# A change to a kernel

A Trainium2 kernel in Tile for eight cores. Each change is traced through the code before it is run; then its result is given, and at the end why.

## The reference

~~~python
import numpy as np
import jax
import jax.numpy as jnp
def _softmax(x, axis=-1):
    return jax.nn.softmax(x, axis=axis)
def _gelu(x):
    return jax.nn.gelu(x, approximate=True)
def _silu(x):
    return jax.nn.silu(x)
def _sigmoid(x):
    return jax.nn.sigmoid(x)
def _layernorm(x, axis=-1, eps=1e-05):
    m = jnp.mean(x, axis=axis, keepdims=True)
    v = jnp.var(x, axis=axis, keepdims=True)
    return (x - m) / jnp.sqrt(v + eps)
def _scatter_add(tgt, idx, src, axis=0):
    return tgt.at[idx].add(src)
def _segment_sum(src, seg, n):
    return jax.ops.segment_sum(src, seg, n)
kernel_name = 'mk_macaron_d1_jaxref_r4_12f82f'
def setup_float32(seed: int=0):
    np.random.seed(seed)
    _w = jnp.asarray
    def _L0_attn_setup():
        import jax, jax.numpy as jnp
        import numpy as np
        import math
        B, T, E, H = (4, 512, 256, 16)
        D = E // H
        rng = jax.random.key(0)
        k1, k2, k3, k4, k5 = jax.random.split(rng, 5)
        scale_w = 1.0 / math.sqrt(E)
        return {'query': jax.random.normal(k1, (B, T, E), jnp.float32), 'key': jax.random.normal(k2, (B, T, E), jnp.float32), 'value': jax.random.normal(k3, (B, T, E), jnp.float32), 'in_proj_weight': jax.random.normal(k4, (3 * E, E), jnp.float32) * scale_w, 'out_proj_weight': jax.random.normal(k5, (E, E), jnp.float32) * scale_w}
    _L0_attn_in = _L0_attn_setup()
    def _L0_ffn_setup():
        import jax, jax.numpy as jnp
        import numpy as np
        E = 8
        K = 2
        D = 256
        B, N = (4, 1024)
        DC = 128
        key = jax.random.key(0)
        ks = jax.random.split(key, 6)
        x = jax.random.normal(ks[0], (B, N, D), jnp.float32)
        cond = jax.random.normal(ks[1], (B, N, DC), jnp.float32)
        mask = jnp.ones((B, N), jnp.float32)
        W_shared = jax.random.normal(ks[2], (D, D), jnp.float32) * 0.02
        W_expert = jax.random.normal(ks[3], (D, D), jnp.float32) * 0.02
        W_gate = jax.random.normal(ks[4], (D, E - 1), jnp.float32) * 0.02
        bias = jnp.zeros((D,), jnp.float32)
        return dict(x=x, cond=cond, mask=mask, W_shared=W_shared, W_expert=W_expert, W_gate=W_gate, bias=bias)
    _L0_ffn_in = _L0_ffn_setup()
    _d = {'L0_attn_query': _L0_attn_in['query'], 'L0_attn_key': _L0_attn_in['key'], 'L0_attn_value': _L0_attn_in['value'], 'L0_attn_in_proj_weight': _L0_attn_in['in_proj_weight'], 'L0_attn_out_proj_weight': _L0_attn_in['out_proj_weight'], 'L0_ffn_cond': _L0_ffn_in['cond'], 'L0_ffn_mask': _L0_ffn_in['mask'], 'L0_ffn_W_shared': _L0_ffn_in['W_shared'], 'L0_ffn_W_expert': _L0_ffn_in['W_expert'], 'L0_ffn_W_gate': _L0_ffn_in['W_gate'], 'L0_ffn_bias': _L0_ffn_in['bias']}
    _x0 = _d['L0_attn_query']
    _d['L0_attn_query'] = jax.random.normal(jax.random.fold_in(jax.random.key(0), 1), (8, 1024, 256), dtype=_x0.dtype)
    del _x0
    return _d
def reference_float32(L0_attn_query, L0_attn_key, L0_attn_value, L0_attn_in_proj_weight, L0_attn_out_proj_weight, L0_ffn_cond, L0_ffn_mask, L0_ffn_W_shared, L0_ffn_W_expert, L0_ffn_W_gate, L0_ffn_bias):
    def _L0_attn_ref(query, key, value, in_proj_weight, out_proj_weight):
        import jax, jax.numpy as jnp
        import numpy as np
        import math
        B, T, E, H = (4, 512, 256, 16)
        D = E // H
        b, t, e = query.shape
        qkv = jnp.einsum('bte,fe->btf', query, in_proj_weight).reshape(b, t, 3, H, D)
        q = jnp.transpose(qkv[:, :, 0], (0, 2, 1, 3))
        k = jnp.transpose(qkv[:, :, 1], (0, 2, 1, 3))
        v = jnp.transpose(qkv[:, :, 2], (0, 2, 1, 3))
        q = q / math.sqrt(D)
        scores = jnp.einsum('bhqd,bhkd->bhqk', q, k)
        pos = jnp.arange(t)
        causal = pos[:, None] >= pos[None, :]
        scores = jnp.where(causal[None, None], scores, jnp.float32(-jnp.inf))
        attn = jax.nn.softmax(scores, axis=-1)
        out = jnp.einsum('bhqk,bhkd->bhqd', attn, v)
        out = jnp.transpose(out, (0, 2, 1, 3)).reshape(b, t, e)
        out = jnp.einsum('bte,fe->btf', out, out_proj_weight)
        return out
    def _L0_ffn_ref(x, cond, mask, W_shared, W_expert, W_gate, bias):
        import jax, jax.numpy as jnp
        import numpy as np
        E = 8
        K = 2
        D = 256
        B, N = (4, 1024)
        DC = 128
        b, n, d = x.shape
        T = b * n
        xf = x.reshape(T, d)
        scores = jax.nn.softmax(xf @ W_gate, axis=-1)
        expert_weights, _ = jax.lax.top_k(scores, K)
        expert_weights = expert_weights / expert_weights.sum(-1, keepdims=True)
        expert_indices = (jnp.arange(T * K) % E).reshape(T, K)
        te = expert_indices.reshape(-1)
        w = expert_weights.reshape(-1)
        capacity = K * T // E
        order = jnp.argsort(te, stable=True)
        sorted_e = te[order]
        hist = jnp.bincount(te, length=E)
        starts = jnp.concatenate([jnp.zeros((1,), hist.dtype), jnp.cumsum(hist)[:-1]])
        pos = jnp.arange(T * K) - starts[sorted_e]
        valid = pos < capacity
        dest = jnp.where(valid, sorted_e * capacity + pos, E * capacity)
        tok = order // K
        gathered = jnp.zeros((E * capacity + 1, d), x.dtype).at[dest].set(xf[tok])
        gathered = gathered[:-1]
        y = gathered @ W_expert.T
        contrib = w[order][:, None] * y[jnp.minimum(dest, E * capacity - 1)]
        moe_out = jnp.zeros((T, d), x.dtype).at[tok].add(jnp.where(valid[:, None], contrib, 0.0))
        shared = xf @ W_shared.T
        out = (shared + moe_out + bias).reshape(b, n, d)
        return out
    x = L0_attn_query
    x = x + 0.5 * _L0_ffn_ref(_layernorm(x, axis=-1), L0_ffn_cond, L0_ffn_mask, L0_ffn_W_shared, L0_ffn_W_expert, L0_ffn_W_gate, L0_ffn_bias)
    x = x + _L0_attn_ref(_layernorm(x, axis=-1), L0_attn_key, L0_attn_value, L0_attn_in_proj_weight, L0_attn_out_proj_weight)
    x = x + 0.5 * _L0_ffn_ref(_layernorm(x, axis=-1), L0_ffn_cond, L0_ffn_mask, L0_ffn_W_shared, L0_ffn_W_expert, L0_ffn_W_gate, L0_ffn_bias)
    return x
_drawn_inputs = setup_float32
def setup_float32(seed=0):
    import zlib
    import numpy as np
    out = dict(_drawn_inputs(seed))
    spreads = {'L0_ffn_bias': (0.0, 0.1)}
    factors = {}
    for name, (base, spread) in spreads.items():
        noise = np.random.default_rng([zlib.crc32(name.encode()), seed]).standard_normal(out[name].shape)
        drawn = base * np.exp(spread * noise) if base else spread * noise
        out[name] = jnp.asarray(drawn.astype(out[name].dtype))
    for name, factor in factors.items():
        out[name] = (out[name] * factor).astype(out[name].dtype)
    return out
def setup_inputs():
    return {k: jnp.asarray(v).astype(jnp.bfloat16) for k, v in setup_float32(0).items()}
def reference(**inputs):
    out = reference_float32(**{k: v.astype(jnp.float32) for k, v in inputs.items()})
    return jax.tree.map(lambda v: v.astype(jnp.bfloat16), out)
~~~

## The kernel

This version passes the check below.

~~~python
from concourse import mybir
import concourse.bass as bass
F32 = mybir.dt.float32
BF = mybir.dt.bfloat16
I32 = mybir.dt.int32
U16 = mybir.dt.uint16
ALU = mybir.AluOpType
ACTF = mybir.ActivationFunctionType
AX = mybir.AxisListType
PE = mybir.EngineType.PE
LIMIT = 64.0
SCALE = 0.25
EPS = 1e-5
NT = 8
H = 16
VW = 17
CHECK_AFTER = 3
EARLY = 10
O_BANK = 6
def input_shard_spec():
    return {"L0_attn_query": (("core_a", "core_b", "hbm"), None, None)}
def kernel(tc, ins, outs):
    nc = tc.nc
    x_in = ins["L0_attn_query"]
    out = outs[0]
    with (
        tc.sbuf_pool(name="const", bufs=1) as cp,
        tc.sbuf_pool(name="work", bufs=3) as wp,
        tc.sbuf_pool(name="probs", bufs=6) as pp,
        tc.psum_pool(name="psum", bufs=1) as psp,
    ):
        x_sb = cp.tile([128, NT, 256], BF, name="x_sb")
        xv = x_in[0].rearrange("(t p) e -> p t e", p=128)
        xT = cp.tile([128, 2, NT * 128], BF, name="xT")
        wsT = cp.tile([128, 2, 256], BF, name="wsT")
        weT = cp.tile([128, 2, 256], BF, name="weT")
        wiT = cp.tile([128, 2, 768], BF, name="wiT")
        woT = cp.tile([128, 2, 256], BF, name="woT")
        hb = cp.tile([128, 256], BF, name="hb")
        nc.scalar.dma_start(out=x_sb[:, 0:2, :], in_=xv[:, 0:2, :])
        nc.sync.dma_start_transpose(out=wsT[:], in_=ins["L0_ffn_W_shared"][:, :])
        nc.sync.dma_start_transpose(out=weT[:], in_=ins["L0_ffn_W_expert"][:, :])
        nc.scalar.dma_start(out=hb[:], in_=ins["L0_ffn_bias"].rearrange("(o e) -> o e", o=1).to_broadcast([128, 256]))
        nc.scalar.dma_start(out=x_sb[:, 2:8, :], in_=xv[:, 2:8, :])
        nc.sync.dma_start_transpose(out=wiT[:], in_=ins["L0_attn_in_proj_weight"][:, :])
        nc.sync.dma_start_transpose(out=xT[:, :, 256:1024], in_=x_in[0, 256:1024, :])
        nc.sync.dma_start_transpose(out=woT[:], in_=ins["L0_attn_out_proj_weight"][:, :])
        ident = cp.tile([128, 128], BF, name="ident")
        cofs = cp.tile([128, 128], BF, name="cofs")
        cdia = cp.tile([128, 128], BF, name="cdia")
        nhalf = cp.tile([128, NT], F32, name="nhalf")
        hmask = cp.tile([128, 8], F32, name="hmask")
        parm = cp.tile([128, 2], F32, name="parm")
        pmask = cp.tile([128, 2, 128], BF, name="pmask")
        ones = cp.tile([128, 128], F32, name="ones")
        hb2 = cp.tile([128, 256], BF, name="hb2")
        def constants():
            nc.vector.memset(ident[:], 1.0)
            nc.vector.memset(hmask[:], 1.0)
            nc.vector.memset(cofs[:], -1.0 / 256)
            nc.vector.memset(nhalf[:], -0.5)
            nc.gpsimd.affine_select(out=ident[:], in_=ident[:], pattern=[[-1, 128]], compare_op=ALU.is_equal,
                                    fill=0.0, base=0, channel_multiplier=1)
            nc.gpsimd.affine_select(out=hmask[:], in_=hmask[:], pattern=[[-16, 8]], compare_op=ALU.is_ge,
                                    fill=0.0, base=0, channel_multiplier=1)
            nc.gpsimd.affine_select(out=hmask[:], in_=hmask[:], pattern=[[16, 8]], compare_op=ALU.is_ge,
                                    fill=0.0, base=15, channel_multiplier=-1)
            nc.vector.tensor_tensor(out=cdia[:], in0=ident[:], in1=cofs[:], op=ALU.add)
            nc.vector.tensor_reduce(out=parm[:], in_=hmask[:].rearrange("p (g r) -> p r g", r=2), axis=AX.X, op=ALU.add)
            nc.vector.memset(pmask[:], 1.0)
            for r in range(2):
                nc.vector.tensor_scalar(out=pmask[:, r], in0=pmask[:, r], scalar1=parm[:, r:r + 1], scalar2=None, op0=ALU.mult)
            nc.vector.memset(v_sb[:, :, :, 16:17], 1.0)
        qkT = cp.tile([128, 4, NT * 128], BF, name="qkT")
        qm = cp.tile([128, 2, 2, NT * 128], BF, name="qm")
        v_sb = cp.tile([128, NT, H, VW], BF, name="v_sb")
        mabs = cp.tile([128, 4, 128], BF, name="mabs")
        wcT = cp.tile([128, 2, 256], BF, name="wcT")
        ps = psp.tile([128, 8, 512], F32, name="ps")
        o = ps[:, O_BANK, 0:H * VW].rearrange("p (h d) -> p h d", d=VW)
        banks = [4, 5, 7]
        turn = [0]
        def scratch(dims, dtype):
            turn[0] += 1
            ap = ps[:, banks[turn[0] % len(banks)], :]
            if dtype == BF:
                ap = ap.bitcast(BF)
            ap = ap[:, 0:dims[0] * (dims[1] if len(dims) > 1 else 1)]
            return ap.rearrange("p (a b) -> p a b", a=dims[0]) if len(dims) > 1 else ap
        def evac(out_ap, in_ap, eng):
            if eng == "s":
                nc.scalar.copy(out_ap, in_ap)
            else:
                nc.vector.tensor_copy(out_ap, in_ap)
        def stats(src, name, bufs=None, half=False):
            st = wp.tile([128, 6], F32, name="st" + name, bufs=bufs)
            mv = wp.tile([128, 2], F32, name="mv" + name, bufs=bufs)
            rs = wp.tile([128, 1], F32, name="rs" + name, bufs=bufs)
            nc.vector.bn_stats(out=st[:], in_=src)
            nc.vector.bn_aggr(out=mv[:], in_=st[:])
            nc.vector.tensor_scalar(out=rs[:], in0=mv[:, 1:2], scalar1=EPS, scalar2=4.0 if half else 1.0, op0=ALU.add, op1=ALU.mult)
            nc.gpsimd.tensor_tensor(out=rs[:], in0=rs[:], in1=nhalf[:, 0:1], op=ALU.pow)
            return mv, rs
        def transposed(src, name, eng):
            p = scratch((2, 128), BF)
            for ec in range(2):
                nc.tensor.transpose(p[:, ec, :], src[:, ec * 128:(ec + 1) * 128], ident[:])
            xt = wp.tile([128, 2, 128], BF, name="xt" + name)
            evac(xt[:], p, eng)
            return xt
        def residual(src, name, bufs=None):
            xb = wp.tile([128, 256], F32, name="xb" + name, bufs=bufs)
            nc.gpsimd.tensor_tensor(out=xb[:], in0=src, in1=hb2[:], op=ALU.add)
            return xb
        def ffn_mm(lhs, rs, xb, dst, name):
            p = scratch((256,), F32)
            for ec in range(2):
                nc.tensor.matmul(p, lhsT=lhs(ec), rhs=wcT[:, ec, :], start=(ec == 0), stop=(ec == 1))
            nc.vector.scalar_tensor_tensor(out=dst, in0=p, scalar=rs, in1=xb[:], op0=ALU.mult, op1=ALU.add)
        x1 = [cp.tile([128, 256], BF, name=f"x1_{t}") for t in range(NT)]
        on_all = cp.tile([128, NT, 256], BF, name="on_all")
        on = [on_all[:, t, :] for t in range(NT)]
        live = {}
        def centre(w, first):
            if first:
                live["pc"] = [scratch((256,), F32) for _ in range(2)]
            for ec in range(2):
                for k in range(2):
                    nc.tensor.matmul(live["pc"][ec], lhsT=(cdia if k == ec else cofs)[:], rhs=w[:, k, :],
                                     start=(first and k == 0), stop=(not first and k == 1), skip_group_check=True)
            if not first:
                nc.scalar.copy(wcT[:, 0], live["pc"][0])
                nc.vector.tensor_copy(wcT[:, 1], live["pc"][1])
        mva = cp.tile([128, NT, 2], F32, name="mva")
        rsa = cp.tile([128, NT, 1], F32, name="rsa")
        def a0(t):
            st = wp.tile([128, 6], F32, name="sta")
            nc.vector.bn_stats(out=st[:], in_=x_sb[:, t, :])
            nc.vector.bn_aggr(out=mva[:, t, :], in_=st[:])
        def a1(t0, t1):
            nc.vector.tensor_scalar(out=rsa[:, t0:t1], in0=mva[:, t0:t1, 1:2], scalar1=EPS, scalar2=4.0, op0=ALU.add, op1=ALU.mult)
            nc.gpsimd.tensor_tensor(out=rsa[:, t0:t1, 0], in0=rsa[:, t0:t1, 0], in1=nhalf[:, t0:t1], op=ALU.pow)
        def ax(t):
            live["a", t] = rsa[:, t, :], residual(x_sb[:, t, :], "a")
        def a2(t):
            rs, xb = live.pop(("a", t))
            xt = live.pop(("xT", t), None)
            ffn_mm(lambda ec: xt[:, ec, :] if xt is not None else xT[:, ec, t * 128:(t + 1) * 128], rs, xb, x1[t][:], "a")
            live["b", t] = stats(x1[t][:], "b")
        def a3(t):
            mv, rs = live.pop(("b", t))
            xn = wp.tile([128, 256], BF, name="xn")
            nc.vector.tensor_scalar(out=xn[:], in0=x1[t][:], scalar1=mv[:, 0:1], scalar2=rs[:], op0=ALU.subtract, op1=ALU.mult)
            live["n", t] = xn
        def b1(t):
            live["nT", t] = transposed(live.pop(("n", t)), "b", "s")
        def b2(t):
            xt = live["nT", t]
            sl = slice(t * 128, (t + 1) * 128)
            pq, pk = scratch((2, 128), F32), scratch((2, 128), F32)
            for qk, dst in enumerate((pq, pk)):
                for c in range(2):
                    for ec in range(2):
                        nc.tensor.matmul(dst[:, c, :], lhsT=wiT[:, ec, (2 * qk + c) * 128:(2 * qk + c + 1) * 128],
                                         rhs=xt[:, ec, :], start=(ec == 0), stop=(ec == 1), skip_group_check=True)
            if t == 0:
                for r in range(2):
                    nc.scalar.activation(out=qm[:, :, r, sl], in_=pq, func=ACTF.Copy, scale=parm[:, r:r + 1])
                nc.vector.tensor_copy(qkT[:, 2:4, sl], pk)
                nc.vector.tensor_copy(qkT[:, 0:2, sl], pq)
            else:
                nc.vector.tensor_copy(qkT[:, 0:2, sl], pq)
                for r in range(2):
                    nc.vector.tensor_scalar(out=qm[:, :, r, sl], in0=qkT[:, 0:2, sl], scalar1=parm[:, r:r + 1], scalar2=None, op0=ALU.mult)
                nc.scalar.copy(qkT[:, 2:4, sl], pk)
        def b3(t):
            xt = live.pop(("nT", t))
            pv = scratch((256,), F32)
            for ec in range(2):
                nc.tensor.matmul(pv, lhsT=xt[:, ec, :], rhs=wiT[:, ec, 512:768], start=(ec == 0), stop=(ec == 1))
            evac(v_sb[:, t, :, 0:16], pv.rearrange("p (h d) -> p h d", d=16), "s")
        def b4(t):
            sl = slice(t * 128, (t + 1) * 128)
            if t == 0:
                nc.vector.tensor_scalar(out=mabs[:].bitcast(U16), in0=qkT[:, :, sl].bitcast(U16), scalar1=0x7FFF, scalar2=None,
                                        op0=ALU.bitwise_and)
            else:
                ab = wp.tile([128, 4, 128], BF, name="ab")
                nc.vector.tensor_scalar(out=ab[:].bitcast(U16), in0=qkT[:, :, sl].bitcast(U16), scalar1=0x7FFF, scalar2=None,
                                        op0=ALU.bitwise_and)
                nc.vector.tensor_tensor(out=mabs[:], in0=mabs[:], in1=ab[:], op=ALU.max)
        safe = cp.tile([128, 1], I32, name="safe")
        def normalise(dst):
            rl = wp.tile([128, H, 1], F32, name="rl")
            nc.vector.reciprocal(rl[:], o[:, :, 16:17])
            nc.vector.tensor_tensor(out=dst.rearrange("p (h d) -> p h d", d=16), in0=o[:, :, 0:16],
                                    in1=rl[:].to_broadcast([128, H, 16]), op=ALU.mult)
        def key_tiles(i):
            if i <= 1:
                return list(range(i + 1))
            return list(range(i - 1)) + [i, i - 1]
        chunks = [(i, j, h) for i in range(NT) for j in key_tiles(i) for h in range(2)]
        probs = {}
        pairs = {}
        def scores(ns):
            for n in ns:
                pairs[n] = n % 2 if n < EARLY else (n - EARLY + 2) % 3
            for c in range(2):
                for n in ns:
                    i, j, h = chunks[n]
                    for g2 in range(2):
                        g = 2 * h + g2
                        rows = slice(32 * g, 32 * g + 32)
                        nc.tensor.matmul(ps[:, 2 * pairs[n] + g2, c * 256:(c + 1) * 256], lhsT=qkT[rows, 2 + c, j * 128:(j + 1) * 128],
                                         rhs=qm[rows, c, :, i * 128:(i + 1) * 128], start=True, stop=True,
                                         tile_position=(32 * g, 0), skip_group_check=True)
            for n in ns:
                i, j, h = chunks[n]
                pt = pp.tile([128, 8, 128], BF, name="pt")
                nc.scalar.activation(out=pt[:].rearrange("p (b e) q -> p b (e q)", b=2), in_=ps[:, 2 * pairs[n]:2 * pairs[n] + 2, :],
                                     func=ACTF.Exp, scale=SCALE)
                if j == i:
                    nc.gpsimd.affine_select(out=pt[:], in_=pt[:], pattern=[[0, 8], [1, 128]], compare_op=ALU.is_ge,
                                            fill=0.0, base=0, channel_multiplier=-1)
                probs[n] = pt
        left = {i: 2 * (i + 1) for i in range(NT)}
        def weigh(n):
            i, j, h = chunks[n]
            first = left[i] == 2 * (i + 1)
            left[i] -= 1
            pt = probs.pop(n)
            for e in range(8):
                g2, c, r = e // 4, e // 2 % 2, e % 2
                head = 8 * c + 2 * (2 * h + g2) + r
                nc.tensor.matmul(o[:, head, :], lhsT=pt[:, e, :], rhs=v_sb[:, j, head, :],
                                 start=(first and e == 0), stop=(left[i] == 0 and e == 7), skip_group_check=True)
            if left[i] == 0:
                if i <= CHECK_AFTER:
                    normalise(on[i])
                else:
                    onf = wp.tile([128, 256], BF, name="onf")
                    normalise(onf[:])
                    nc.vector.copy_predicated(on[i], safe[:].to_broadcast([128, 256]), onf[:])
                for fn in (c1, c2, d1, d2):
                    todo.append((fn, i))
        every = [cp.tile([128, 8, 256], BF, name=f"every{t}") for t in range(NT)]
        mine = [cp.tile([128, 256], BF, name=f"mine{t}") for t in range(NT)]
        def c1(i):
            live["oT", i] = transposed(on[i], "c", "v")
        def c2(i):
            xt = live.pop(("oT", i))
            p = scratch((256,), F32)
            for ec in range(2):
                nc.tensor.matmul(p, lhsT=xt[:, ec, :], rhs=woT[:, ec, :], start=(ec == 0), stop=(ec == 1))
            x2 = wp.tile([128, 256], BF, name="x2")
            nc.vector.tensor_tensor(out=x2[:], in0=p, in1=x1[i][:], op=ALU.add)
            live["x2", i] = x2
        def d1(i):
            x2 = live["x2", i]
            live["x2T", i] = transposed(x2, "d", "v")
            _, rs = stats(x2[:], "d", half=True)
            live["d", i] = rs[:], residual(x2[:], "d")
        def d2(i):
            xt = live.pop(("x2T", i))
            rs, xb = live.pop(("d", i))
            ffn_mm(lambda ec: xt[:, ec, :], rs, xb, mine[i][:], "d")
            sending.append(i)
        def bound_check():
            mx = wp.tile([128, 4], F32, name="mx")
            nc.vector.tensor_reduce(out=mx[:], in_=mabs[:], axis=AX.X, op=ALU.max)
            pr = wp.tile([128, 2, 1], F32, name="pr")
            nc.vector.tensor_tensor(out=pr[:, :, 0], in0=mx[:, 0:2], in1=mx[:, 2:4], op=ALU.mult)
            pg = wp.tile([128, 2, 8], F32, name="pg")
            nc.vector.tensor_tensor(out=pg[:], in0=pr[:].to_broadcast([128, 2, 8]),
                                    in1=hmask[:].rearrange("p (o g) -> p o g", o=1).to_broadcast([128, 2, 8]), op=ALU.mult)
            pb = scratch((16,), F32)
            nc.tensor.matmul(pb, lhsT=ones[:], rhs=pg[:].rearrange("p c g -> p (c g)"), start=True, stop=True)
            bnd = wp.tile([128, 1], F32, name="bnd")
            nc.vector.tensor_reduce(out=bnd[:], in_=pb, axis=AX.X, op=ALU.max)
            nc.vector.tensor_scalar(out=safe[:], in0=bnd[:], scalar1=LIMIT / SCALE, scalar2=None, op0=ALU.is_le)
        def exact_attention():
            cm = wp.tile([128, 1920], BF, name="cm", bufs=1)
            nc.gpsimd.memset(cm[:], 0.0)
            nc.gpsimd.affine_select(out=cm[:], in_=cm[:], pattern=[[-1, 1920]], compare_op=ALU.is_ge,
                                    fill=-3.0e38, base=896, channel_multiplier=1)
            with tc.For_i(0, NT) as i, tc.For_i(0, 2) as c, tc.For_i(0, 8) as s8:
                qs = wp.tile([128, 128], BF, name="qs", bufs=1)
                nc.vector.tensor_scalar(out=qs[:], in0=qkT[:, bass.ds(c, 1), bass.ds(i * 128, 128)].rearrange("p a b -> p (a b)"),
                                        scalar1=hmask[:, bass.ds(s8, 1)], scalar2=SCALE, op0=ALU.mult, op1=ALU.mult)
                kc = wp.tile([128, 1024], BF, name="kc", bufs=1)
                nc.vector.tensor_copy(kc[:], qkT[:, bass.ds(c + 2, 1), :].rearrange("p a b -> p (a b)"))
                vc = wp.tile([128, NT, VW], BF, name="vc", bufs=1)
                nc.vector.tensor_copy(vc[:], v_sb[:, :, bass.ds(c * 8 + s8, 1), :].rearrange("p t a d -> p t (a d)"))
                sm = wp.tile([128, 1024], F32, name="sm", bufs=1)
                for k0 in range(0, 1024, 512):
                    s = scratch((512,), F32)
                    nc.tensor.matmul(s, lhsT=qs[:], rhs=kc[:, k0:k0 + 512], start=True, stop=True)
                    nc.vector.tensor_tensor(out=sm[:, k0:k0 + 512], in0=s, in1=cm[:, bass.ds(i * -128 + (896 + k0), 512)], op=ALU.add)
                m1 = wp.tile([128, 1], F32, name="m1", bufs=1)
                nc.vector.tensor_reduce(out=m1[:], in_=sm[:], axis=AX.X, op=ALU.max)
                nc.vector.tensor_scalar(out=m1[:], in0=m1[:], scalar1=-1.0, scalar2=None, op0=ALU.mult)
                pe = wp.tile([128, 1024], BF, name="pe", bufs=1)
                nc.scalar.activation(out=pe[:], in_=sm[:], func=ACTF.Exp, bias=m1[:])
                pT = scratch((NT, 128), BF)
                for j in range(NT):
                    nc.tensor.transpose(pT[:, j, :], pe[:, j * 128:(j + 1) * 128], ident[:])
                pt = wp.tile([128, NT, 128], BF, name="pte", bufs=1)
                nc.vector.tensor_copy(pt[:], pT)
                for j in range(NT):
                    nc.tensor.matmul(o[:, 0, :], lhsT=pt[:, j, :], rhs=vc[:, j, :], start=(j == 0), stop=(j == NT - 1),
                                     skip_group_check=True)
                rl = wp.tile([128, 1], F32, name="rle", bufs=1)
                nc.vector.reciprocal(rl[:], o[:, 0, 16:17])
                nc.vector.tensor_scalar(out=on_all[:, bass.ds(i, 1), bass.ds(c * 128 + s8 * 16, 16)].rearrange("p a b -> p (a b)"),
                                        in0=o[:, 0, 0:16], scalar1=rl[:], scalar2=None, op0=ALU.mult)
        todo, sending = [], []
        start_of = {i: i * (i + 1) for i in range(NT)}
        weighed = [0]
        held = []
        def weigh_upto(n):
            while weighed[0] < n:
                weigh(weighed[0])
                weighed[0] += 1
        weighed = [EARLY - 2]
        def quad(m, steps=1):
            if m + 1 < len(chunks) // 2:
                scores([2 * m + 2, 2 * m + 3])
            if steps and len(todo) > 6:
                step()
            while weighed[0] < 2 * m:
                weigh(weighed[0])
                weighed[0] += 1
            for _ in range(steps):
                step()
        def step():
            if todo:
                fn, i = todo.pop(0)
                fn(i)
        ordered = {PE, mybir.EngineType.DVE, mybir.EngineType.Activation, mybir.EngineType.Pool}
        with tc.manual_schedule(engines=ordered):
            n = w = 0
            def score_early(t):
                nonlocal n
                if n < EARLY and chunks[n][0] <= t:
                    scores([n])
                    n += 1
            def weigh_early(lag):
                nonlocal w
                if w < n - lag and w < EARLY - 2:
                    weigh(w)
                    w += 1
            constants()
            a0(0)
            a1(0, 1)
            a0(1)
            centre(wsT, True)
            live["xT", 0] = transposed(x_sb[:, 0, :], "a", "s")
            a1(1, 2)
            nc.vector.tensor_scalar(out=hb2[:], in0=hb[:], scalar1=0.5, scalar2=None, op0=ALU.mult)
            ax(0)
            ax(1)
            centre(weT, False)
            live["xT", 1] = transposed(x_sb[:, 1, :], "a", "s")
            a0(2)
            a0(3)
            a2(0)
            a1(2, 4)
            a2(1)
            a3(0)
            ax(2)
            b1(0)
            a0(4)
            a0(5)
            b2(0)
            a3(1)
            score_early(0)
            score_early(0)
            b3(0)
            a2(2)
            a0(6)
            a0(7)
            a1(4, 8)
            b1(1)
            for t in range(1, NT):
                if t + 2 < NT:
                    ax(t + 2)
                b2(t)
                b3(t)
                if t + 1 < NT:
                    a3(t + 1)
                if t + 2 < NT:
                    a2(t + 2)
                score_early(t)
                if t < 4:
                    score_early(t)
                weigh_early(2)
                if t < 4:
                    weigh_early(2)
                if t + 1 < NT:
                    b1(t + 1)
            while n < EARLY:
                score_early(NT)
            gate = nc.gpsimd.memset(ones[:], 1.0)
            tc.hold_ready_signals([list(range(8))], gate.ins)
            banks[:] = [7]
            for i in range(CHECK_AFTER + 1, NT):
                nc.gpsimd.memset(on[i], 0.0)
            while w < EARLY - 2:
                weigh_early(0)
            split = start_of[CHECK_AFTER + 1] // 2
            bounds = list(range(NT))
            for m in range(EARLY // 2 - 1, split):
                quad(m, 0)
                for _ in range(2):
                    if bounds:
                        b4(bounds.pop(0))
                if not bounds:
                    bound_check()
                    bounds = None
            assert bounds is None
            while weighed[0] < 2 * split:
                weigh(weighed[0])
                weighed[0] += 1
        flag = nc.values_load(safe[0:1, 0:1], min_val=0, max_val=1)
        with tc.If(flag == 0, preferred_fallthrough_block=False):
            exact_attention()
        with tc.collective(replica_groups=[list(range(8))], shared_outs=[e[:] for e in every], sems=NT) as cc:
            pending = []
            def send():
                i = sending.pop(0)
                cc.remote_dma_broadcast_einops(every[i][:], mine[i][:], remote_sem=cc.sems[i], repeat="R p f -> S p R f")
                pending.append(i)
            def receive():
                i = pending.pop(0)
                cc.wait_inc(cc.sems[i], 16, acquire=[every[i][:]])
                nc.sync.dma_start(out=out[:, i * 128:(i + 1) * 128, :].rearrange("r p f -> p r f"), in_=every[i][:])
            with tc.manual_schedule(engines=ordered):
                for m in range(split, len(chunks) // 2):
                    if len(pending) > 1:
                        receive()
                    if sending:
                        send()
                    quad(m)
                while weighed[0] < len(chunks):
                    weigh(weighed[0])
                    weighed[0] += 1
                while todo:
                    step()
                while sending:
                    send()
                while pending:
                    receive()
~~~

## The check

Each version is built for the chip and then run in the instruction-level simulator with its race detector on. The run must end, and the outputs must be finite and agree with the reference within bounds. A version can fail by a data race, a semaphore race, a deadlock, NaN or inf, wrong values, a read of memory that it has not written, or a refusal by the build. The simulator fills memory that was never written with NaN and refuses most reads of bytes that still belong to an earlier tile. Tile gives a tile its slot at its first write; tiles of one tag take their slots in the order in which the code first writes them, while other ready work may be reordered; a deadlock over slots is found when the kernel is built.

## Change 1, to the kernel above

~~~diff
--- before.py
+++ after.py
@@ -15,7 +15,7 @@
 H = 16
 VW = 17
 CHECK_AFTER = 3
-EARLY = 10
+EARLY = 14
 O_BANK = 6
 def input_shard_spec():
     return {"L0_attn_query": (("core_a", "core_b", "hbm"), None, None)}
@@ -117,7 +117,8 @@
             for ec in range(2):
                 nc.tensor.matmul(p, lhsT=lhs(ec), rhs=wcT[:, ec, :], start=(ec == 0), stop=(ec == 1))
             nc.vector.scalar_tensor_tensor(out=dst, in0=p, scalar=rs, in1=xb[:], op0=ALU.mult, op1=ALU.add)
-        x1 = [cp.tile([128, 256], BF, name=f"x1_{t}") for t in range(NT)]
+        x1_all = cp.tile([128, NT, 256], BF, name="x1_all")
+        x1 = [x1_all[:, t, :] for t in range(NT)]
         on_all = cp.tile([128, NT, 256], BF, name="on_all")
         on = [on_all[:, t, :] for t in range(NT)]
         live = {}
@@ -145,12 +146,12 @@
         def a2(t):
             rs, xb = live.pop(("a", t))
             xt = live.pop(("xT", t), None)
-            ffn_mm(lambda ec: xt[:, ec, :] if xt is not None else xT[:, ec, t * 128:(t + 1) * 128], rs, xb, x1[t][:], "a")
-            live["b", t] = stats(x1[t][:], "b")
+            ffn_mm(lambda ec: xt[:, ec, :] if xt is not None else xT[:, ec, t * 128:(t + 1) * 128], rs, xb, x1[t], "a")
+            live["b", t] = stats(x1[t], "b")
         def a3(t):
             mv, rs = live.pop(("b", t))
             xn = wp.tile([128, 256], BF, name="xn")
-            nc.vector.tensor_scalar(out=xn[:], in0=x1[t][:], scalar1=mv[:, 0:1], scalar2=rs[:], op0=ALU.subtract, op1=ALU.mult)
+            nc.vector.tensor_scalar(out=xn[:], in0=x1[t], scalar1=mv[:, 0:1], scalar2=rs[:], op0=ALU.subtract, op1=ALU.mult)
             live["n", t] = xn
         def b1(t):
             live["nT", t] = transposed(live.pop(("n", t)), "b", "s")
@@ -235,31 +236,32 @@
                 nc.tensor.matmul(o[:, head, :], lhsT=pt[:, e, :], rhs=v_sb[:, j, head, :],
                                  start=(first and e == 0), stop=(left[i] == 0 and e == 7), skip_group_check=True)
             if left[i] == 0:
-                if i <= CHECK_AFTER:
-                    normalise(on[i])
-                else:
-                    onf = wp.tile([128, 256], BF, name="onf")
-                    normalise(onf[:])
-                    nc.vector.copy_predicated(on[i], safe[:].to_broadcast([128, 256]), onf[:])
+                normalise(on[i])
                 for fn in (c1, c2, d1, d2):
                     todo.append((fn, i))
         every = [cp.tile([128, 8, 256], BF, name=f"every{t}") for t in range(NT)]
         mine = [cp.tile([128, 256], BF, name=f"mine{t}") for t in range(NT)]
         def c1(i):
             live["oT", i] = transposed(on[i], "c", "v")
+            live["x1b", i] = residual(x1[i], "d")
         def c2(i):
             xt = live.pop(("oT", i))
             p = scratch((256,), F32)
             for ec in range(2):
                 nc.tensor.matmul(p, lhsT=xt[:, ec, :], rhs=woT[:, ec, :], start=(ec == 0), stop=(ec == 1))
             x2 = wp.tile([128, 256], BF, name="x2")
-            nc.vector.tensor_tensor(out=x2[:], in0=p, in1=x1[i][:], op=ALU.add)
-            live["x2", i] = x2
+            nc.vector.tensor_tensor(out=x2[:], in0=p, in1=x1[i], op=ALU.add)
+            xb = wp.tile([128, 256], F32, name="xb2")
+            if i < NT - 1:
+                nc.vector.tensor_tensor(out=xb[:], in0=p, in1=live.pop(("x1b", i))[:], op=ALU.add)
+            live["x2", i] = x2, xb, p
         def d1(i):
-            x2 = live["x2", i]
-            live["x2T", i] = transposed(x2, "d", "v")
+            x2, xb, p = live["x2", i]
+            live["x2T", i] = transposed(x2, "d", "v" if i < NT - 1 else "s")
             _, rs = stats(x2[:], "d", half=True)
-            live["d", i] = rs[:], residual(x2[:], "d")
+            if i == NT - 1:
+                nc.vector.tensor_tensor(out=xb[:], in0=p, in1=live.pop(("x1b", i))[:], op=ALU.add)
+            live["d", i] = rs[:], xb
         def d2(i):
             xt = live.pop(("x2T", i))
             rs, xb = live.pop(("d", i))
@@ -283,36 +285,54 @@
             nc.gpsimd.memset(cm[:], 0.0)
             nc.gpsimd.affine_select(out=cm[:], in_=cm[:], pattern=[[-1, 1920]], compare_op=ALU.is_ge,
                                     fill=-3.0e38, base=896, channel_multiplier=1)
-            with tc.For_i(0, NT) as i, tc.For_i(0, 2) as c, tc.For_i(0, 8) as s8:
-                qs = wp.tile([128, 128], BF, name="qs", bufs=1)
-                nc.vector.tensor_scalar(out=qs[:], in0=qkT[:, bass.ds(c, 1), bass.ds(i * 128, 128)].rearrange("p a b -> p (a b)"),
-                                        scalar1=hmask[:, bass.ds(s8, 1)], scalar2=SCALE, op0=ALU.mult, op1=ALU.mult)
-                kc = wp.tile([128, 1024], BF, name="kc", bufs=1)
-                nc.vector.tensor_copy(kc[:], qkT[:, bass.ds(c + 2, 1), :].rearrange("p a b -> p (a b)"))
-                vc = wp.tile([128, NT, VW], BF, name="vc", bufs=1)
-                nc.vector.tensor_copy(vc[:], v_sb[:, :, bass.ds(c * 8 + s8, 1), :].rearrange("p t a d -> p t (a d)"))
-                sm = wp.tile([128, 1024], F32, name="sm", bufs=1)
-                for k0 in range(0, 1024, 512):
-                    s = scratch((512,), F32)
-                    nc.tensor.matmul(s, lhsT=qs[:], rhs=kc[:, k0:k0 + 512], start=True, stop=True)
-                    nc.vector.tensor_tensor(out=sm[:, k0:k0 + 512], in0=s, in1=cm[:, bass.ds(i * -128 + (896 + k0), 512)], op=ALU.add)
-                m1 = wp.tile([128, 1], F32, name="m1", bufs=1)
-                nc.vector.tensor_reduce(out=m1[:], in_=sm[:], axis=AX.X, op=ALU.max)
-                nc.vector.tensor_scalar(out=m1[:], in0=m1[:], scalar1=-1.0, scalar2=None, op0=ALU.mult)
-                pe = wp.tile([128, 1024], BF, name="pe", bufs=1)
-                nc.scalar.activation(out=pe[:], in_=sm[:], func=ACTF.Exp, bias=m1[:])
-                pT = scratch((NT, 128), BF)
-                for j in range(NT):
-                    nc.tensor.transpose(pT[:, j, :], pe[:, j * 128:(j + 1) * 128], ident[:])
-                pt = wp.tile([128, NT, 128], BF, name="pte", bufs=1)
-                nc.vector.tensor_copy(pt[:], pT)
-                for j in range(NT):
-                    nc.tensor.matmul(o[:, 0, :], lhsT=pt[:, j, :], rhs=vc[:, j, :], start=(j == 0), stop=(j == NT - 1),
-                                     skip_group_check=True)
-                rl = wp.tile([128, 1], F32, name="rle", bufs=1)
-                nc.vector.reciprocal(rl[:], o[:, 0, 16:17])
-                nc.vector.tensor_scalar(out=on_all[:, bass.ds(i, 1), bass.ds(c * 128 + s8 * 16, 16)].rearrange("p a b -> p (a b)"),
-                                        in0=o[:, 0, 0:16], scalar1=rl[:], scalar2=None, op0=ALU.mult)
+            with tc.For_i(0, NT) as i:
+                with tc.For_i(0, 2) as c, tc.For_i(0, 8) as s8:
+                    qs = wp.tile([128, 128], BF, name="qs", bufs=1)
+                    nc.vector.tensor_scalar(out=qs[:], in0=qkT[:, bass.ds(c, 1), bass.ds(i * 128, 128)].rearrange("p a b -> p (a b)"),
+                                            scalar1=hmask[:, bass.ds(s8, 1)], scalar2=SCALE, op0=ALU.mult, op1=ALU.mult)
+                    kc = wp.tile([128, 1024], BF, name="kc", bufs=1)
+                    nc.vector.tensor_copy(kc[:], qkT[:, bass.ds(c + 2, 1), :].rearrange("p a b -> p (a b)"))
+                    vc = wp.tile([128, NT, VW], BF, name="vc", bufs=1)
+                    nc.vector.tensor_copy(vc[:], v_sb[:, :, bass.ds(c * 8 + s8, 1), :].rearrange("p t a d -> p t (a d)"))
+                    sm = wp.tile([128, 1024], F32, name="sm", bufs=1)
+                    for k0 in range(0, 1024, 512):
+                        s = scratch((512,), F32)
+                        nc.tensor.matmul(s, lhsT=qs[:], rhs=kc[:, k0:k0 + 512], start=True, stop=True)
+                        nc.vector.tensor_tensor(out=sm[:, k0:k0 + 512], in0=s, in1=cm[:, bass.ds(i * -128 + (896 + k0), 512)], op=ALU.add)
+                    m1 = wp.tile([128, 1], F32, name="m1", bufs=1)
+                    nc.vector.tensor_reduce(out=m1[:], in_=sm[:], axis=AX.X, op=ALU.max)
+                    nc.vector.tensor_scalar(out=m1[:], in0=m1[:], scalar1=-1.0, scalar2=None, op0=ALU.mult)
+                    pe = wp.tile([128, 1024], BF, name="pe", bufs=1)
+                    nc.scalar.activation(out=pe[:], in_=sm[:], func=ACTF.Exp, bias=m1[:])
+                    pT = scratch((NT, 128), BF)
+                    for j in range(NT):
+                        nc.tensor.transpose(pT[:, j, :], pe[:, j * 128:(j + 1) * 128], ident[:])
+                    pt = wp.tile([128, NT, 128], BF, name="pte", bufs=1)
+                    nc.vector.tensor_copy(pt[:], pT)
+                    for j in range(NT):
+                        nc.tensor.matmul(o[:, 0, :], lhsT=pt[:, j, :], rhs=vc[:, j, :], start=(j == 0), stop=(j == NT - 1),
+                                         skip_group_check=True)
+                    rl = wp.tile([128, 1], F32, name="rle", bufs=1)
+                    nc.vector.reciprocal(rl[:], o[:, 0, 16:17])
+                    nc.vector.tensor_scalar(out=on_all[:, bass.ds(i, 1), bass.ds(c * 128 + s8 * 16, 16)].rearrange("p a b -> p (a b)"),
+                                            in0=o[:, 0, 0:16], scalar1=rl[:], scalar2=None, op0=ALU.mult)
+                oc = wp.tile([128, 256], BF, name="oc", bufs=1)
+                nc.vector.tensor_copy(oc[:], on_all[:, bass.ds(i, 1), :].rearrange("p a b -> p (a b)"))
+                p = scratch((2, 128), BF)
+                for ec in range(2):
+                    nc.tensor.transpose(p[:, ec, :], oc[:, ec * 128:(ec + 1) * 128], ident[:])
+                ot = wp.tile([128, 2, 128], BF, name="ot", bufs=1)
+                nc.vector.tensor_copy(ot[:], p)
+                y = scratch((256,), F32)
+                for ec in range(2):
+                    nc.tensor.matmul(y, lhsT=ot[:, ec, :], rhs=woT[:, ec, :], start=(ec == 0), stop=(ec == 1))
+                x1i = x1_all[:, bass.ds(i, 1), :].rearrange("p a b -> p (a b)")
+                nc.vector.tensor_tensor(out=x1i, in0=y, in1=x1i, op=ALU.add)
+            nc.gpsimd.memset(on_all[:], 0.0)
+            nc.gpsimd.memset(v_sb[:, :, :, 0:16], 0.0)
+            nc.gpsimd.memset(qm[:], 0.0)
+            for pt in probs.values():
+                nc.gpsimd.memset(pt[:], 1.0)
         todo, sending = [], []
         start_of = {i: i * (i + 1) for i in range(NT)}
         weighed = [0]
@@ -362,11 +382,11 @@
             centre(weT, False)
             live["xT", 1] = transposed(x_sb[:, 1, :], "a", "s")
             a0(2)
-            a0(3)
             a2(0)
-            a1(2, 4)
             a2(1)
             a3(0)
+            a0(3)
+            a1(2, 4)
             ax(2)
             b1(0)
             a0(4)
@@ -375,49 +395,44 @@
             a3(1)
             score_early(0)
             score_early(0)
+            b1(1)
             b3(0)
             a2(2)
             a0(6)
             a0(7)
             a1(4, 8)
-            b1(1)
             for t in range(1, NT):
                 if t + 2 < NT:
                     ax(t + 2)
-                b2(t)
-                b3(t)
                 if t + 1 < NT:
                     a3(t + 1)
+                b2(t)
+                if t + 1 < NT:
+                    b1(t + 1)
+                score_early(t)
+                b3(t)
                 if t + 2 < NT:
                     a2(t + 2)
+                weigh_early(2)
                 score_early(t)
-                if t < 4:
-                    score_early(t)
                 weigh_early(2)
-                if t < 4:
-                    weigh_early(2)
-                if t + 1 < NT:
-                    b1(t + 1)
             while n < EARLY:
                 score_early(NT)
             gate = nc.gpsimd.memset(ones[:], 1.0)
             tc.hold_ready_signals([list(range(8))], gate.ins)
             banks[:] = [7]
-            for i in range(CHECK_AFTER + 1, NT):
-                nc.gpsimd.memset(on[i], 0.0)
             while w < EARLY - 2:
                 weigh_early(0)
             split = start_of[CHECK_AFTER + 1] // 2
             bounds = list(range(NT))
             for m in range(EARLY // 2 - 1, split):
                 quad(m, 0)
-                for _ in range(2):
+                for _ in range(3):
                     if bounds:
                         b4(bounds.pop(0))
-                if not bounds:
+                if m == split - 2:
                     bound_check()
-                    bounds = None
-            assert bounds is None
+            assert not bounds
             while weighed[0] < 2 * split:
                 weigh(weighed[0])
                 weighed[0] += 1
@@ -444,6 +459,7 @@
                 while weighed[0] < len(chunks):
                     weigh(weighed[0])
                     weighed[0] += 1
+                banks[:] = [7, 0, 2]
                 while todo:
                     step()
                 while sending:
~~~

### Trace

1. The diff in order.
 - `EARLY` goes from 10 to 14: it moves `pairs`, the `weighed = [EARLY - 2]` start and the first quad.
 - `x1` becomes eight slices of one tile, `x1_all`.
 - `a2` and `a3` take those APs.
 - `weigh` normalises straight into `on[i]`; `onf` and `copy_predicated` go.
 - `c1` adds a Pool `residual(x1[i], "d")` (tag `xbd`). `c2` adds tile `xb2` and a second DVE read of PSUM `p`. `d1(7)` reads `p` later and evacuates on ScalarE.
 - `exact_attention` now projects and adds into `x1_all`, then overwrites `on_all`, `v_sb`, `qm` and the pending `pt` tiles.
 - The prologue is reordered (`a0(3)`, `a1(2, 4)`, `b1`, `a3`, scores, weighs).
 - The `on[i]` memsets go; `b4` runs three per quad; `bound_check` runs at `m == split - 2`.
 - `banks[:] = [7, 0, 2]` is set before the tail.

2. `EARLY`. The chunks of tile i start at i(i+1): 0, 2, 6, 12, 20, and so on, 72 in all. Before the loop, two `score_early(0)` calls give n=2.
 - t=1: score 2 (n=3), weigh 0, score 3 (n=4), weigh 1.
 - t=4: chunks 8 and 9 are scored, 6 and 7 weighed.
 - t=6: chunks 12 and 13 (tile 3) are scored, n=14, w=12.
 - t=7: `n < EARLY` fails, and `w < n - lag` is 12<12, false.

 The gate `chunks[n][0] <= t` holds each time. The loop ends with w=12, which equals `EARLY - 2`, so `weighed` agrees.

3. Are keys, queries and values written before use? `score_early(t)` follows `b2(t)`, which writes `qkT` and `qm` of tile t; at t=1 the chunk is (1,0,0). It now precedes `b3(t)`, but scores do not read `v_sb`. Weighs follow `b3(t)` and use j ≤ t. Closed.

4. Slots of `pt` (6). The early phase holds at most n−w=3. In `quad(6, 0)`, chunks 14 and 15 join 12 and 13: four. Later quads also peak at four before weighing. No slot wait depends on a later weigh that the fixed order puts behind it.

5. Score banks. Chunk 12 takes pair 0 and 13 pair 1; 14 takes (0+2)%3=2, and 15 pair 0. Chunks 14 and 15 thus write banks 4, 5 and 0, 1.
 - Is scratch still live in 4 or 5? `banks[:] = [7]` is set before any quad, and every earlier scratch consumer is already emitted, so the tracked dependence orders them.
 - Do row tiles share a bank? The Trainium skill's PSUM page warns that different row tiles must not write one bank at once. Within a chunk, `g2` selects both the row group and the bank; in a quad the two chunks have consecutive pairs mod 3, hence different banks. In the early phase n%2 equals h, so a bank keeps one row group. On reuse, the Exp read of the bank stands between the two writes. Closed.

6. The quads. `split` is 20//2=10, so m runs 6, 7, 8, 9. `b4` runs 3, 3 and 2 times, so all eight are done at m=8, where `bound_check` follows in the same trip. The assertion sees an empty list. `ones` was set by `gate`, and `mabs` is first written whole by `b4(0)`. `safe` is written before `values_load`.

7. Prologue order.
 - `a1(2, 4)` follows `a0(2)` and `a0(3)`. `a2(2)` comes later. `ax(3)` and `a2(3)` run at t=1.
 - `a3(2)` at t=1 needs `a2(2)`, issued before the loop; `a3(3)` at t=2 needs `a2(3)` from t=1.
 - `b1(1)` precedes the loop and follows `a3(1)`, so `b2(1)` finds `live["nT", 1]`.
 - `b1(t+1)` before `b3(t)` makes two `xtb` tiles live against three slots. `xn`, `mvb`, `rsb` and `xba` hold two at most.

 Each read has its producer earlier in program order, so the ordered engines can advance.

8. Scratch rotation 4, 5, 7. The long-lived pair is `live["pc"]`: two turns, then one transpose on the third bank, then the second `centre` finishes the pair. That stretch is unchanged. Elsewhere `b2` takes two banks and emits their evacuations before returning; `b1`, `b3` and `a2` consume theirs at once. No reordered call lets a bank be overwritten ahead of an unissued reader.

9. Output tile. `normalise(on[i])` writes all 16 heads by 16 columns of `on[i]`, so the removed memset is not needed by `c1`. Tile 4's first chunk is 20, weighed after the branch. The next `start` in bank 6 comes after the two `normalise` reads of `o`, tracked as a conflict on `ps`.

10. `c1`, `c2`, `d1` for i<7. `xbd` = x1 + 0.5·bias in fp32 on Pool, both operands in SBUF, so Pool's lack of PSUM access is respected. `c2` forms `x2` and then `xb = p + xbd`; each DVE instruction has one PSUM input, within the PSUM page's limit of one. Scratch is bank 7 alone here, and `d1`'s transpose overwrites it after both reads are emitted. The sum x1 + attention + 0.5·bias equals the old `x2` plus `hb2`, without the bf16 rounding. `ffn_mm` takes `xb[:]` as before.

11. i=7: is `p` overwritten before `d1` reads it? `left[7]` reaches 0 at chunk 71. Quad 35 weighs only chunks below 70, so 70 and 71 are weighed in the final `while`, and `banks[:] = [7, 0, 2]` is set before `c1(7)` runs. `c1`, `c2`, `d1`, `d2` take four consecutive turns; with three banks, `c2` and `d1` differ, and `d2` also differs from `c2`. So the late read finds `p` intact. The last scores use pairs 58%3=1 and 59%3=2; their Exp reads precede scratch on bank 2, and bank 0 is older. `xb2` is first written in `d1(7)` and read in `d2(7)`.

12. Are the `c` steps free of the branch? All `quad(m, 0)` calls have `steps=0`, so both `step()` sites are skipped. `todo` keeps tiles 0 to 3 until after the `If`, so `c1` reads `x1` and `on` in their post-branch state.

13. The branch when unsafe. Each i fills all 256 columns of `on_all[i]`, transposes `oc`, multiplies by `woT` and adds to `x1_all[i]`. Then `on_all`, the value columns and `qm` become 0. `probs` holds exactly chunks 20 and 21, set to 1. Column 16 of `v_sb` stays 1, later scores are 0 and Exp gives 1, so denominators are positive and `on` is 0: `x2 = x1`, already complete. Widths fit: `pT` is 1024 bf16, one 2 KiB bank. `x1i` is both input and output of one elementwise op at the same elements. Does the input take it? Maxima near 3.3 give about 16·11=176 < 256, so probably not; either path is consistent.

14. Space: `xb2` adds 3 KiB, `oc` and `ot` 1 KiB, and `onf` frees 1.5 KiB. Small growth. No collective semaphore or send order changes; `gate` stays before `hold_ready_signals`.

15. Nothing found fails. The riskiest new access is the late read of `p` in `d1(7)` after another scratch turn; `banks[:] = [7, 0, 2]`, placed before `c2(7)`, closes it. The remaining doubt is how the builder treats the writes to outer tiles inside the `If`. The forecast is a pass.

Verdict before the run: it passes the check (chance of passing: 86 in 100).

### Result

The version passed the check.

## Why change 1 passed

A near version gave wrong values:

~~~text
AssertionError: relative error 2.338181e-01 > 2e-2
assert 0.2338181367267008 < 0.02
~~~

From that version to this one:

~~~diff
--- before.py
+++ after.py
@@ -460,4 +460,5 @@
                     weigh(weighed[0])
                     weighed[0] += 1
+                banks[:] = [7, 0, 2]
                 while todo:
                     step()
~~~

The riskiest place is tile 7. `c2` leaves the projection in `p`, and `d1` first runs `transposed(x2, "d", "v" if i < NT - 1 else "s")`, then reads `p` again in `nc.vector.tensor_tensor(out=xb[:], in0=p, ...)`. Both areas come from `scratch`. `quad(35)` weighs chunks below 70, so 70 and 71 fall to the closing loop and all four steps of tile 7 run after `banks[:] = [7, 0, 2]`. The turns of `c2` and `d1` are consecutive, so they take different banks.

The near version lacks only that line. With `banks` still `[7]`, the transpose overwrites `p`: 2×128 bf16 are 512 bytes, the first 128 of `p`'s 256 fp32 columns. Tile would order overwrite and read as written, so the error is of values, not a race. `xb` then holds transposed `x2` bits instead of the attention output in half of one tile of eight, 1/16 of the elements. An error of order one there gives about sqrt(1/16) = 0.25 overall, likely the reported 0.2338. Tiles 0 to 6 read `p` twice in `c2`, before the transpose. The rule comes from the code; the Trainium skill's PSUM page adds that a transpose overwrites.

On a chip. No chip run of this version is shown, and a pass in the simulator leaves that open.

The trace in hindsight. The forecast was right. Step 11 decided it: three banks keep `p` intact until the late read, and the near version's failure confirms this. Step 4 is false: "Later quads also peak at four before weighing." `quad(7, 0)` scores 16 and 17 while 12 to 15 are unweighed, so six `pt` tiles are held, exactly `bufs=6`; four remain after weighing. The conclusion stands because six slots suffice. Step 13's "Maxima near 3.3" is a guess that decided nothing; whether the run took the fallback is not shown. The pass settles the doubt in step 15 that the builder might refuse writes to outer tiles inside `tc.If`; the fallback's values when taken are not shown.

To carry over. When a change delays a second read of a rotating PSUM scratch area past another `scratch` call, count the banks in rotation at that moment and check that no call in between returns the same bank.
